# A change to a kernel

A Trainium2 kernel in raw Bass. Each change is traced through the code before it is run; then its result is given, and at the end why.

## The inputs

The reference program's inputs, by name, type and shape:

~~~text
x: float32 [16, 64, 256]
ctx_1024: float32 [16, 1601, 256]
L0_xattn_Wq: float32 [256, 256]
L0_xattn_bq: float32 [256]
L0_xattn_Wk: float32 [256, 256]
L0_xattn_bk: float32 [256]
L0_xattn_Wv: float32 [256, 256]
L0_xattn_bv: float32 [256]
L0_xattn_Wo: float32 [256, 256]
L0_xattn_bo: float32 [256]
L0_xattn_w1: float32 [64, 3]
L0_xattn_b1: float32 [64]
L0_xattn_w2: float32 [64, 64]
L0_xattn_b2: float32 [64]
L0_xattn_w3: float32 [1, 64]
L0_xattn_b3: float32 [1]
L0_attn_ln_g: float32 [256]
L0_attn_ln_b: float32 [256]
L0_attn_mix_w: float32 [256, 1, 3]
L0_attn_mix_b: float32 [256]
L0_attn_Wi: float32 [256, 256]
L0_attn_bi: float32 [256]
L0_attn_Wsin: float32 [256, 64]
L0_attn_bsin: float32 [64]
L0_attn_Wd: float32 [256, 64]
L0_attn_bd: float32 [64]
L0_attn_Wsel: float32 [256, 64]
L0_attn_bsel: float32 [64]
L0_attn_Wso: float32 [64, 256]
L0_attn_bso: float32 [256]
L0_attn_Wg: float32 [256, 256]
L0_attn_bg: float32 [256]
L0_attn_Wout: float32 [256, 256]
L0_attn_bout: float32 [256]
L0_ffn_w_gate: float32 [704, 256]
L0_ffn_w_up: float32 [704, 256]
L0_ffn_w_down: float32 [256, 704]
~~~

## The kernel

This version passes the check below. Parts that the changes do not touch are left out, as marked.

~~~python
from contextlib import ExitStack
import concourse.bass as bass
from concourse import mybir
ALU = mybir.AluOpType
ACT = mybir.ActivationFunctionType
AX = mybir.AxisListType
F32 = mybir.dt.float32
F32R = mybir.dt.float32r
I32 = mybir.dt.int32
P = 128
B = 16
SQ = 64
D = 256
DB = D // P
NTOK = B * SQ
TILES = NTOK // P
H = 16
HD = D // H
SK = 1601
NPAIR = H // 2
PPB = NPAIR // DB
QT4 = H // 4
RT = P // PPB
CH = [(0, 400), (400, 400), (800, 400), (1200, 401)]
NCH = len(CH)
CW = max(w for _, w in CH)
KTILES = (SK + P - 1) // P
KLAST = SK - (KTILES - 1) * P
KEVEN = KLAST + KLAST % 2
GW = 4 * P
S1U = NCH * NPAIR
VU = (KTILES + 1) // 2
S2U = VU * PPB
DH = 64
SD = 64
FF = 704
FT = (FF + P - 1) // P
FLAST = FF - (FT - 1) * P
FC = FF // 2
QB = 16
EPS = 1e-5
NPR = 5
VR = D + D // 2
NKF = 2
LOG_T_MAX = 2.302585092994046
LOG_T_MIN = -LOG_T_MAX
STEPS = S1U
HALF = P // 2
def before(u):
    return (u - 3, 0) if u >= 3 else ((S1U - 3, S1U - 2, S1U - 1)[(u + 1) % 3], 1)
def unit1(u):
    return u // NPAIR, S1_P[u]
PJ_PLAN = [(1, ("k", 4, 0)), (3, ("v", 4, 0)), (5, ("k", 5, 0)), (9, ("v", 5, 0)), (11, ("k", 6, 0)),
           (12, ("v", 6, 0)), (13, ("m",)), (17, ("k", 0, 1)), (19, ("v", 0, 1)), (21, ("k", 1, 1)), (23, ("v", 1, 1)),
           (25, ("k", 2, 1)), (27, ("v", 2, 1)), (29, ("k", 3, 1)), (31, ("v", 3, 1))]
N_M = sum(w[0] == "m" for _, w in PJ_PLAN)
N_OLD = sum(w[0] != "m" and w[-1] == 0 for _, w in PJ_PLAN)
N_NEW = len(PJ_PLAN) - N_M - N_OLD
CTX_AT = {1: (5, 0), 9: (6, 0), 11: (0, 1), 15: (1, 1), 20: (2, 1), 24: (3, 1), 28: (4, 1)}
UNTIL = [(lo + w - 1) // (2 * P) for lo, w in CH]
S2_IDLE = (38, 39)
S2_AT = [s for s in range(14, 14 + S2U + 2) if s not in S2_IDLE]
S1_P = [0, 1, 2, 3, 4, 5, 6, 7, 2, 3, 0, 1, 4, 5, 6, 7] + 2 * list(range(NPAIR))
STATS_AT = [1, 3, 8, 10]
MLP_AT = {5: 0, 6: 1, 7: 2}
N_MLP = len(MLP_AT)
W_AT, GELU_AT, C_AT = 2, 5, 9
FIN_AT = [14, 15]
QUERIES_AT = 22
COL = {}
for _n, _w in [("bq", 2), ("bk", 2), ("bv", 2), ("b1", 1), ("b2", 1), ("b3", 1), ("ln_g", 2), ("ln_b", 2),
               ("mix_w", 6), ("mix_b", 2), ("bi", 2), ("bsin", 1), ("bd", 1), ("bsel", 1), ("bso", 2), ("bg", 2)]:
    COL[_n] = sum(w for _, w in COL.values()), _w
NCOL = sum(w for _, w in COL.values())
NCST = 4
QN, QN_HEAD = 10, 6
WQ_CALLS = 6
WT_USES = 9
TL_USES = 15
NCONST, NLATE = 5 + 2 + 16, 8
SC_DIFF, SC_SUMS, SC_VAR, SC_CLIP, SC_N = 2, 7, 15, 16, 22
FIN_PV, FIN_RCP, FIN_N = 4, 6, 8
SETUP_KV = 6 * DB
SETUP_HALVES = SETUP_KV + 4
SETUP_MV = SETUP_LN = SETUP_HALVES + 2 * TILES
SETUP_ALL = SETUP_LN + TILES + DB + 3 + 3
WQ_SLOT = {0: {6: 0, 12: 1, 18: 2, 24: 3}, 1: {10: 4, 16: 5}}
W_SLOT = {1: {12: 0, 14: 1, 16: 2, 18: 3, 21: 4, 24: 5}, 2: {12: 6, 14: 7, 16: 8}}
T_AT = {"wo": 20, "h_t": 26, "state": 29, "u": 31, "g": 33, "y": 42, "out": 44, "x_t": 51, "gate0": 53, "up0": 55,
        "gate1": 57, "up1": 60, "h_t0": 75, "h_t1": 77, "down": 78}
LN_AT = [22, 24, 46]
X1_AT, Z_AT = 25, 43
QUANT_AT = {LN_AT[2] + 1: (0, range(0, 4), range(0, 5)), LN_AT[2] + 2: (0, range(5, 7), range(5, 10)),
            T_AT["up1"] + 2: (1, range(0, 2), range(0, 2)), T_AT["up1"] + 3: (1, range(2, 4), range(2, 5)),
            68: (1, range(5, 7), range(5, 10))}
QUANT_POOL_AT = {LN_AT[2] + 1: (0, range(4, 5)), LN_AT[2] + 2: (0, range(7, 10)), T_AT["up1"] + 3: (1, range(4, 5)),
                 68: (1, range(7, 10))}
TD_STEPS = ["x1a", "bn2", "ag2", "xin", "bn3", "ag3", "h0", "c1g0", "c1g1", "c2g0", "c2g1", "c3g0", "c3g1", "dec",
            "dec2", "drive", "selh", "zero", "scan", "ss", "gg", "y0", "y1", "x2a", "bn4", "ag4", "xn4", "gate0", "up0",
            "gate1", "up1", "outs"]
TD = {n: i for i, n in enumerate(TD_STEPS)}
TD_N = len(TD_STEPS)
TA_STEPS = ["ht0", "ht1", "xst", "dec", "sel", "u0", "u1", "g0", "g1", "xq", "th0", "th1", "hq0", "hq1"]
TA = {n: i for i, n in enumerate(TA_STEPS)}
TA_N = len(TA_STEPS)
TG_STEPS = ["xt", "var2", "rstd2", "var3", "rstd3", "x1", "base", "zm", "zt", "var4", "rstd4"]
TG = {n: i for i, n in enumerate(TG_STEPS)}
TG_N = len(TG_STEPS)
class Slot:
    def __init__(self, it, r, b=None, back=0):
        self.it, self.r, self.b, self.back = it, r, b, back
        self.first = 1 if b is None else 0
        self.par = r % 2
        self.tail = b is None or 3 <= b <= B + 2
        self.last = None
        if back == 0 and r == 1 and (b is None or 5 <= b <= B + 3):
            self.last = Slot(it, r, b, 1)
    def lin(self, k, c=0):
        return self.it * (2 * k) + (2 * k * self.first + k * self.r + c)
    def tile(self, k, c=0):
        return self.it * k + (c - k + k * self.first - k * self.back)
    def prev(self):
        if self.b is None:
            return Slot(self.it, self.r - 1)
        return Slot((self.b - 2) // 2, 1 + (self.b - 2) % 2, self.b - 1)
    def unit(self, step, lag):
        return (self, step - lag) if step >= lag else (self.prev(), STEPS + step - lag)
    def second(self, step, lag):
        at, s = (step - lag, self)
        if at < S2_AT[0]:
            at, s = STEPS + at, self.prev()
        return s, (S2_AT.index(at) if at in S2_AT else S2U)
    def td(self, name):
        return self.tile(TD_N, 1 if name is None else TD[name] + 2)
    def ta(self, name):
        return self.tile(TA_N, TA[name] + 1)
    def tg(self, name):
        return self.tile(TG_N, TG[name] + 1)
    def quant_alone(self):
        return self.b is not None and self.b >= B + 2
    def tl(self, use):
        return self.tile(TL_USES, use + 1)
    def qc(self, call):
        return self.tile(2 * QN, QN * (WQ_CALLS + call + 1))
    def q32(self, off):
        return self.it * 128 + 128 * ((self.r + off) // 2 + 1 + self.first)
    def context_at(self, step):
        return step in CTX_AT and self.has(*((-1, B - 2) if CTX_AT[step][1] else (0, B - 1)))
    def place(self, w, off):
        return (self.par + off + w) % NKF
    def has(self, lo, hi):
        return self.b is None or lo <= self.b <= hi
    def pj(self, n):
        if self.b is None:
            return self.lin(N_M + N_OLD + N_NEW, N_NEW + N_OLD + N_NEW - (N_M + N_OLD + N_NEW) + n)
        full = N_M + N_OLD + N_NEW
        if self.b == -1:
            return n
        if self.b == 0:
            return N_NEW + n
        if self.b <= B - 1:
            return N_NEW + N_OLD + N_NEW + full * (self.b - 1) + n
        return N_NEW + N_OLD + N_NEW + full * (B - 2) + N_M + N_OLD + n
    def after(self, what):
        return next(use + 1 for _, use, w in self.plan() if w == what)
    def plan(self):
        got = []
        for step, what in PJ_PLAN:
            if what[0] == "m":
                ok = self.has(1, B)
            elif what[-1] == 0:
                ok = self.has(0, B - 1)
            else:
                ok = self.has(-1, B - 2)
            if ok:
                got.append((step, self.pj(len(got)), what))
        return got
def need(eng, sem, value):
    if isinstance(value, int) and value <= 0:
        return
    eng.wait_ge(sem, value)
def run(eng, slot):
    for b in (-1, 0, 1, 2, 3, 4):
        slot(Slot((b - 1) // 2, 1 + (b - 1) % 2, b))
    with eng.bass.Fori(1, B // 2 - 2, engines=(eng.engine,), hint_back_edge=True) as it:
        slot(Slot(it, 1))
        slot(Slot(it, 2))
    for b in range(B - 1, B + 4):
        slot(Slot((b - 1) // 2, 1 + (b - 1) % 2, b))
def build(nc, t, q_dram, out):
    ctx = ExitStack()
    with ctx:
        def sb(name, shape, dt=F32):
            return ctx.enter_context(nc.sbuf_tensor(name, shape, dt))
        def ps(name):
            return ctx.enter_context(nc.psum_tensor(name, [P, 512], F32))
        def sem(name):
            return ctx.enter_context(nc.semaphore(name))
# ... lines 199 to 222 left out
        cr = sb("cr", [P, NKF, 2, DB, 2 * P], F32R)
        kt = [sb(f"kt{i}", [P, DB, SK + 2]) for i in range(2)]
        vt = [sb(f"vt{i}", [P, KTILES * VR]) for i in range(2)]
        xs = xn = vt[1][:, 0:TILES * D].rearrange("p (a b) -> p a b", b=D)
        xnt = kt[1][:, :, 0:NTOK]
        def vblocks(i):
            return vt[i][:, :].rearrange("p (k n) -> p k n", n=3 * HD)
        def vhead(i, k, m, g, r, j):
            at = VR * k + 3 * HD * (4 * g + 2 * (r // 2) + j) + HD * (r % 2)
            return vt[i][0:m, at:at + 2 * HD]
        qbd = [sb(f"qbd{i}", [P, DB, P]) for i in range(2)]
        q2bd = [sb(f"q2bd{i}", [P, DB, P]) for i in range(2)]
# ... lines 235 to 262 left out
        def part(n):
            taken[0] += n
            return late[:, taken[0] - n:taken[0]]
# ... lines 266 to 279 left out
        pvp = ps("pvp")
        pjp = ps("pjp")
        tlp = ps("tlp")
        kv_in, x_in, consts_in = (sem(n) for n in ("kv_in", "x_in", "consts_in"))
# ... lines 284 to 295 left out
        s1_full, s1_max, s1_exp, s1_sum = (sem(n) for n in ("s1_full", "s1_max", "s1_exp", "s1_sum"))
        pj_full, pj_free = sem("pj_full"), sem("pj_free")
        ks_part, ks_ready = sem("ks_part"), sem("ks_ready")
        mlp_full, mlp_free = sem("mlp_full"), sem("mlp_free")
# ... lines 300 to 311 left out
        def col(name, k=0, n=P):
            return cols[0:n, COL[name][0] + k:COL[name][0] + k + 1]
# ... lines 314 to 318 left out
            def wide(x):
                return x.unsqueeze(2).to_broadcast([P, nb, QB])
# ... lines 321 to 345 left out
        def blocks16(v):
            return v.rearrange("p (a b) -> p a b", b=QB)
        def hidden_rows(call):
            v = (xn4, hb)[call]
            return blocks16(v[:, :]), v.shape[1] // QB
        def weight_rows(call):
            if call < 4:
                v = (gate_raw, up_raw)[call // 2][:, 3 * (call % 2):3 * (call % 2) + 3, :].rearrange("p a b -> p (a b)")
            else:
                v = down_raw[:, call - 4, :]
            return blocks16(v), v.shape[1] // QB, QN * call
        block = ctx.enter_context(nc.Block())
        def bank_of(s, what):
            return tlp if s.b == -1 and what[0] == "v" else pjp
        def span(start, size):
            return slice(start, start + size) if isinstance(start, int) else bass.ds(start, size)
        @block.sync
        def _(sp):
            def rowblocks(name):
                return t[name].rearrange("(c p) n -> p c n", p=P)
            def load_context(w, batch):
                lo = 2 * P * w
                n = min(2 * P, SK - lo)
                sp.dma_start(stage[:, w, :, 0:n], t["ctx"][batch, :, lo:lo + n]
                             .rearrange("a (c p) k -> p (a c) k", p=P)).then_inc(ctx_in[w], 16)
# ... lines 371 to 389 left out
            for q in range(8):
# ... lines 391 to 393 left out
                sp.dma_start(wo[rows_, :, :], order[g, i, a, :, :, :]).then_inc(consts_in, 16)
                sp.dma_start(bvs[rows_, :, :], bias[i, a, :, :, lo:lo + DB]).then_inc(consts_in, 16)
            sp.wait_ge(setup_act, 8)
            sp.dma_start(q_dram.rearrange("(g p) n -> p g n", p=P), qt).then_inc(q_out, 16)
            sp.wait_ge(q_out, 16)
            def load_queries(par, start):
                src = q_dram[:, span(start, SQ)].rearrange("(g r d) n -> r d g n", g=DB, d=HD)
                for r in range(2 * PPB):
                    i = r % 2
                    sp.dma_start(qbd[par][HD * r:HD * r + HD, :, SQ * i:SQ * i + SQ], src[r, :, :, :]
                                 ).then_inc(q_in[par], 16)
            sp.wait_ge(q_zero, 1)
            load_queries(0, 0)
            def slot(s):
                if s.tail and s.r == 1:
# ... lines 409 to 411 left out
                    sp.dma_start(xt[:, :], t["x"][span(s.tile(P), P), :]).then_inc(xt_in, 16)
# ... lines 413 to 421 left out
                if s.last:
                    need(sp, td, s.last.td("outs"))
                    sp.dma_start(out[span(s.last.tile(P), P), :], outs[:, :]).then_inc(out_done, 16)
# ... lines 425 to 437 left out
        def _(pe):
            pe.wait_ge(setup, SETUP_KV)
            def queries():
                pe.wait_ge(x_in, 16 * 4)
                banks = [s1p[0], s1p[1], s1p[2], s2p[0]]
                for k in range(4):
                    g, half = k % 2, k // 2
                    pe.wait_ge(setup, SETUP_LN + 4 * (half + 1))
                    for j in range(4):
                        mm = nc.tensor.transpose(banks[k][:, P * j:P * j + P], xn[:, 4 * half + j, P * g:P * g + P],
                                                 ident[:, :])
                    mm.then_inc(setup_pe, 1)
                for k in range(4):
                    g, half = k % 2, k // 2
                    pe.wait_ge(setup_act, 4)
                    for d in range(DB):
                        mm = nc.tensor.matmul(banks[k][:, :], wq[:, d, P * g:P * g + P],
                                              xnt[:, d, 512 * half:512 * half + 512], start=(d == 0), stop=(d == DB - 1))
                    mm.then_inc(setup_pe, 1)
                pe.wait_ge(setup_act, 8)
                pe.wait_ge(consts_in, 16 * NCONST)
                pe.wait_ge(setup, SETUP_ALL)
            def project(s, use, what):
                if what[0] == "m":
                    need(pe, s2_exp, s.lin(S2U, -S2U))
                    need(pe, sc, s.lin(SC_N, 0))
                    for g in range(DB):
                        mm = nc.tensor.matmul(s2p[1][:, P * g:P * g + P], sx[:, g, :], ident[:, :], start=True, stop=True)
                    mm.then_inc(pj_full, 1)
                    return
                need(pe, pj_free, use - 1 if s.b == -1 else use)
                _, w, off = what
                bank = bank_of(s, what)
                need(pe, ctx_lo, s.lin(VU, VU * off + w + 1))
                parts = [(0, 0, 0), (0, 0, 1), (0, 1, 0), (0, 1, 1), (1, 0, 0), (1, 0, 1)]
                c = cr[:, s.place(w, off), :, :, :]
                if what[0] == "k":
                    n = 2 * P if w < VU - 1 else KEVEN
                    for g in range(DB):
                        for cp, wp, d in parts:
                            mm = nc.tensor.matmul(bank[:, 2 * P * g:2 * P * g + n], wkv[:, 0, wp, d, P * g:P * g + P],
                                                  c[:, cp, d, 0:n], start=(cp + wp + d == 0),
                                                  stop=((cp, d) == (1, 1)))
                else:
                    for j in range(min(2, KTILES - 2 * w)):
                        m = P if 2 * w + j < KTILES - 1 else KLAST
                        for cp, wp, d in parts:
                            mm = nc.tensor.matmul(bank[0:m, D * j:D * j + D], c[:, cp, d, P * j:P * j + m],
                                                  wkv[:, 1, wp, d, :], start=(cp + wp + d == 0),
                                                  stop=((cp, d) == (1, 1)))
                mm.then_inc(pj_full, 1)
            def temperature(s, n):
                need(pe, mlp_free, s.lin(N_MLP, n - N_MLP))
# ... lines 491 to 522 left out
            def unit2(v):
                k = 2 * (v // PPB)
                return k, (S1_P[S2_AT[v] % STEPS] + 2) % PPB, [min(P, SK - P * (k + i)) for i in range(min(2, KTILES - k))]
            def scores2(s, units):
# ... lines 527 to 536 left out
                for i in range(len(unit2(units[0])[2])):
                    for g in range(DB):
                        for v in units:
# ... lines 540 to 543 left out
                            mm = nc.tensor.matmul(s2p[v % 2][0:ms[i], at:at + P],
                                                  kt[1 - s.par][rows, g, lo:lo + ms[i]], q2bd[1 - s.par][rows, g, :],
                                                  start=False, stop=True, skip_group_check=True)
                            if i == len(ms) - 1 and g == DB - 1:
                                mm.then_inc(s2_full, 1)
            def values(s, v):
                k, r, ms = unit2(v)
                if v == 0:
                    need(pe, vt_ones, 2)
                    need(pe, fin_c, s.lin(FIN_N, FIN_PV - 2 * FIN_N))
                need(pe, s2_exp, s.lin(S2U, v + 1 - S2U))
                for i in range(len(ms)):
                    for g in range(DB):
                        for j in range(2):
                            q = 2 * g + j
                            at = P * (DB * i + g) + SQ * j
                            mm = nc.tensor.matmul(pvp[32 * q:32 * q + 32, SQ * r:SQ * r + SQ],
                                                  vhead(1 - s.par, k + i, ms[i], g, r, j),
                                                  pring[0:ms[i], v % NPR, at:at + SQ],
                                                  start=(v == 0 and i == 0), stop=(k + i == KTILES - 1),
                                                  skip_group_check=True)
# ... lines 565 to 588 left out
            def tail(s, pos, now):
                def blocks(w, rhs):
                    for g in range(DB):
                        for d in range(DB):
                            last = nc.tensor.matmul(tlp[:, P * g:P * g + P], w[:, d, P * g:P * g + P], rhs[:, d, :],
                                                    start=(d == 0), stop=(d == DB - 1))
                    return last
                if pos == T_AT["wo"]:
                    need(pe, fin_c, s.lin(FIN_N, -FIN_N))
                    pe.wait_ge(wt_out, WT_USES)
                    need(pe, td, s.td(None))
                    if s.has(1, B):
                        need(pe, mlp_free, s.lin(N_MLP, 0))
                    for g in range(DB):
# ... lines 603 to 621 left out
                elif pos == T_AT["y"]:
                    need(pe, td, s.td("ss"))
                    if now.has(1, B):
                        need(pe, mlp_free, now.lin(N_MLP, 0))
                    else:
# ... lines 627 to 654 left out
                elif pos in (T_AT["h_t0"], T_AT["h_t1"]):
                    c = 0 if pos == T_AT["h_t0"] else 1
                    if c == 0:
                        need(pe, qc, s.qc(1))
                        if now.has(1, B):
                            need(pe, mlp_free, now.lin(N_MLP, 0))
                    else:
# ... lines 662 to 675 left out
            def slot(s):
                plan = {step: (use, what) for step, use, what in s.plan()}
                for step in range(STEPS):
                    if s.b == -1 and step == QUERIES_AT:
                        queries()
                    if step % 2 == 0:
                        if s.has(0, B - 1):
                            scores(s, step)
                            scores(s, step + 1)
                        s_, v = s.second(step, 0)
                        if s_.has(1, B) and v < S2U:
                            scores2(s_, (v, v + 1))
                        if step in MLP_AT and s.has(1, B):
                            temperature(s, MLP_AT[step])
                        s_, v = s.second(step, 2)
                        if s_.has(1, B) and v < S2U:
                            values(s_, v)
                            values(s_, v + 1)
                    if step in plan:
                        project(s, *plan[step])
                    if step % 2 == 1 and step in MLP_AT and s.has(1, B):
                        temperature(s, MLP_AT[step])
                    if s.b in W_SLOT and step in W_SLOT[s.b]:
                        weights(s, W_SLOT[s.b][step])
                    if s.last:
                        tail(s.last, step + 2 * STEPS, s)
                    if s.tail:
                        tail(s, step + STEPS * (s.r - 1), s)
            run(pe, slot)
        @block.scalar
        def _(act):
            def queries():
                banks = [s1p[0], s1p[1], s1p[2], s2p[0]]
                for k in range(4):
                    g, half = k % 2, k // 2
                    act.wait_ge(setup_pe, k + 1)
                    nc.scalar.activation(xnt[:, g, 512 * half:512 * half + 512], banks[k][:, :],
                                         ACT.Identity).then_inc(setup_act, 1)
                act.wait_ge(setup, SETUP_HALVES)
                for k in range(4):
                    g, half = k % 2, k // 2
                    act.wait_ge(setup_pe, 4 + k + 1)
                    nc.scalar.activation(qt[:, g, 512 * half:512 * half + 512], banks[k][:, :], ACT.Identity,
                                         bias=halves[:, 4 + g:5 + g], scale=0.25).then_inc(setup_act, 1)
            def project(s, use, what):
                need(act, pj_full, use + 1)
                if what[0] == "v":
                    _, w, off = what
                    n = PPB * min(2, KTILES - 2 * w)
                    m = P if w < VU - 1 else KLAST
                    bank = bank_of(s, what)
                    nc.scalar.activation(
                        vblocks((s.par + off) % 2)[0:m, 4 * PPB * w:4 * PPB * w + 2 * n, :]
                        .rearrange("p k (a e) -> p k a e", a=3)[:, :, 0::2, :],
                        bank[0:m, 0:n * 4 * HD].rearrange("p (k a e) -> p k a e", a=2, e=HD),
                        ACT.Identity).then_inc(pj_free, 1)
                    return
                if what[0] == "m":
                    nc.scalar.activation(shrow[:, :, :].rearrange("p a b -> p (a b)"), s2p[1][:, 0:DB * P],
                                         ACT.Identity).then_inc(pj_free, 1)
                    return
                _, w, off = what
                m = 2 * P if w < VU - 1 else KLAST
                lo = 2 * P * w
                nc.scalar.activation(kt[(s.par + off) % 2][:, :, lo:lo + m],
                                     pjp[:, :].rearrange("p (g k) -> p g k", g=DB)[:, :, 0:m],
                                     ACT.Identity).then_inc(pj_free, 1)
            def gelu(s, n):
                need(act, mlp_full, s.lin(N_MLP, n + 1 - N_MLP))
                nc.scalar.activation(hid[:, n, :], tlp[0:DH, 0:H], ACT.Gelu,
                                     bias=col("b1" if n == 0 else "b2", 0, DH)).then_inc(mlp_free, 1)
            def split_context(s, w, off):
                need(act, ctx_in[w], s.lin(16, 16 * off + 16))
                if w < NKF:
                    need(act, pj_full, s.after(("v", VU + w - NKF, 0)) if s.has(0, B) else 0)
                elif ("v", w - NKF, off) in [what for _, _, what in s.plan()]:
                    need(act, pj_full, s.after(("v", w - NKF, off)))
                else:
                    need(act, pj_full, s.prev().after(("v", w - NKF, 1)))
                n = 2 * P if w < VU - 1 else KEVEN
                nc.scalar.activation(cr[:, s.place(w, off), 0, :, 0:n], stage[:, w, :, 0:n],
                                     ACT.Identity).then_inc(ctx_hi, 1)
            def exp1(s, u):
                c, p = unit1(u)
                w = CH[c][1]
                need(act, s1_max, s.lin(S1U, u + 1))
                was, back = before(u)
                need(act, s1_sum, s.lin(S1U, was + 1 - S1U * back))
                nc.scalar.activation(ering[:, u % 3, 0:w], s1p[u % 3][:, 0:w], ACT.Exp,
                                     bias=negm[s.par][:, p, c:c + 1]).then_inc(s1_exp, 1)
            def exp2(s, v):
                k = v // PPB
                m, n = (P, GW) if k < VU - 1 else (KLAST, GW // 2)
                need(act, s2_full, s.lin(S2U, v + 1 - S2U))
                last = v - NPR if v >= NPR else S2U - 1 - (S2U - 1 - v) % NPR - S2U
                need(act, pv_done, s.lin(S2U, last + 1 - S2U))
                nc.scalar.activation(pring[0:m, v % NPR, 0:n], s2p[v % 2][0:m, 0:n], ACT.Exp).then_inc(s2_exp, 1)
            def weights(use):
                act.wait_ge(wt_full, use + 1)
                if use < 6:
                    dst = (gate_t, up_t)[use // 3]
                    lo = 2 * P * (use % 3)
                    w = min(2 * P, FF - lo)
                    nc.scalar.activation(dst[:, :, lo:lo + w],
                                         tlp[:, :].rearrange("p (d n) -> p d n", d=DB)[:, :, 0:w],
                                         ACT.Identity).then_inc(wt_out, 1)
# ... lines 782 to 789 left out
            def tail(s, pos, now):
                if pos == T_AT["h_t"] + 1:
                    need(act, tl_full, s.tl(1))
                    for g in range(DB):
                        nc.scalar.activation(ht[:, g, :, 1:SQ + 1],
                                             tlp[:, P * g:P * g + P].rearrange("p (b n) -> p b n", b=2), ACT.Identity,
                                             bias=col("ln_b", g), scale=col("ln_g", g)).then_inc(ta, 1)
                elif pos == T_AT["state"] + 1:
                    need(act, tl_full, s.tl(2))
                    for k, (b, sc_) in enumerate(((col("bsin", 0, SD), 1.0), (halves[0:SD, 0:1], 0.5),
                                                  (halves[0:SD, 1:2], 0.5))):
                        nc.scalar.activation(sdt[:, k, :], tlp[0:SD, P * k:P * k + P], ACT.Tanh, bias=b,
                                             scale=sc_).then_inc(ta, 1)
                elif pos == T_AT["u"] + 1:
                    need(act, tl_full, s.tl(3))
                    for g in range(DB):
                        nc.scalar.activation(ut[:, g, :], tlp[:, P * g:P * g + P], ACT.Tanh,
                                             bias=col("bi", g)).then_inc(ta, 1)
                elif pos == T_AT["g"] + 1:
                    need(act, tl_full, s.tl(4))
                    for g in range(DB):
                        nc.scalar.activation(gt[:, g, :], tlp[:, P * g:P * g + P], ACT.Tanh,
                                             bias=halves[:, 2 + g:3 + g], scale=0.5).then_inc(ta, 1)
                elif pos == T_AT["x_t"] + 1:
                    need(act, tl_full, s.tl(7))
                    nc.scalar.activation(xqt[:, :, :].rearrange("p a b -> p (a b)"), tlp[:, 0:D],
                                         ACT.Identity).then_inc(ta, 1)
                elif pos in (T_AT["gate0"] + 1, T_AT["gate1"] + 1):
                    c = 0 if pos == T_AT["gate0"] + 1 else 1
                    need(act, tl_full, s.tl(8 + 2 * c))
                    nc.scalar.activation(th[:, :], tlp[:, 0:FC], ACT.Tanh, scale=0.5).then_inc(ta, 1)
                elif pos == T_AT["h_t0"] + 1:
                    need(act, tl_full, s.tl(12))
                    nc.scalar.activation(hqt[:, 0:4, :].rearrange("p a b -> p (a b)"), tlp[:, :],
                                         ACT.Identity).then_inc(ta, 1)
                elif pos == T_AT["h_t1"] + 1:
                    need(act, tl_full, s.tl(13))
                    nc.scalar.activation(hqt[:, 4, :], tlp[:, 0:P], ACT.Identity)
                    nc.scalar.activation(hqt[0:FLAST, 5, :], tlp[0:FLAST, P:2 * P], ACT.Identity).then_inc(ta, 1)
            def slot(s):
                plan = {step: (use, what) for step, use, what in s.plan()}
                for step in range(STEPS):
                    if s.has(1, B) and step == GELU_AT + 1:
                        gelu(s, 1)
                    if s.has(1, B) and step == C_AT:
                        need(act, sc, s.lin(SC_N, SC_CLIP - SC_N))
                        nc.scalar.activation(lt[:, 2, :], lt[:, 1, :], ACT.Exp, scale=-1.0).then_inc(c_ready, 1)
                    s_, v = s.second(step, 1)
                    if s_.has(1, B) and v < S2U:
                        exp2(s_, v)
                    s_, u = s.unit(step, 1)
                    if s_.has(0, B - 1):
                        exp1(s_, u)
                    if s.has(1, B) and step == W_AT:
                        need(act, sc, s.lin(SC_N, SC_DIFF - SC_N))
                        nc.scalar.activation(st[:, 1, :, :], st[:, 0, :, :], ACT.Exp).then_inc(w_ready, 1)
                    s_, at = s.unit(step, 1)
                    uses = {step_: (use, what) for step_, use, what in s_.plan()}
                    if at in uses:
                        project(s_, *uses[at])
                    if s.b == -1 and step == QUERIES_AT:
                        queries()
                    if s.context_at(step):
                        split_context(s, *CTX_AT[step])
                    if s.b in W_SLOT and step - 1 in W_SLOT[s.b]:
                        weights(W_SLOT[s.b][step - 1])
                    if s.last:
                        tail(s.last, step + 2 * STEPS, s)
                    if s.tail:
                        tail(s, step + STEPS * (s.r - 1), s)
                    if s.has(1, B) and step == GELU_AT:
                        gelu(s, 0)
            run(act, slot)
        @block.gpsimd
        def _(pool):
            nc.gpsimd.memset(powh[:, :], -0.5)
            nc.gpsimd.memset(epst[:, :], EPS).then_inc(setup_pool, 1)
            pool.wait_ge(setup_pool, 1)
            pool.wait_ge(setup, SETUP_MV)
            nc.gpsimd.tensor_tensor(rstd[:, :], mv[:, :, 1], epst[:, :], ALU.add).then_inc(setup_pool, 1)
            pool.wait_ge(setup_pool, 2)
            nc.gpsimd.tensor_tensor(rstd[:, :], rstd[:, :], powh[:, :], ALU.pow).then_inc(setup_pool, 1)
            def divide(s):
                need(pool, fin_c, s.lin(FIN_N, FIN_RCP - 2 * FIN_N))
                nc.gpsimd.tensor_tensor(fin[:, 1, :, :], fin[:, 1, :, :], fin[:, 2, :, :], ALU.mult).then_inc(fin_c, 1)
                need(pool, fin_c, s.lin(FIN_N, FIN_RCP + 1 - 2 * FIN_N))
                bv = bvp[:, :].unsqueeze(2).to_broadcast([P, DB, SQ])
                nc.gpsimd.tensor_tensor(attnt[:, :, SQ * s.par:SQ * s.par + SQ], fin[:, 1, :, :], bv,
                                        ALU.add).then_inc(fin_c, 1)
            def tail(s, pos):
                if pos == 0:
                    need(pool, xt_in, s.tile(16, 16))
                    need(pool, out_done, 16)
                    nc.gpsimd.tensor_tensor(xt[:, :], xt[:, :], rows[:, 0, :], ALU.add).then_inc(tg, 1)
                if pos in LN_AT:
                    n = LN_AT.index(pos)
                    need(pool, td, s.td(("ag2", "ag3", "ag4")[n]))
                    nc.gpsimd.tensor_tensor(rstd[:, n:n + 1], mv[:, n, 1:2], epst[:, 0:1], ALU.add).then_inc(tg, 1)
                    need(pool, tg, s.tg(("var2", "var3", "var4")[n]))
                    nc.gpsimd.tensor_tensor(rstd[:, n:n + 1], rstd[:, n:n + 1], powh[:, 0:1], ALU.pow).then_inc(tg, 1)
                if pos == X1_AT:
                    need(pool, td, s.td("xin"))
                    nc.gpsimd.tensor_tensor(x1[:, :], x1[:, :], xin[:, :], ALU.add).then_inc(tg, 1)
                    need(pool, tg, s.tg("x1"))
                    nc.gpsimd.tensor_tensor(x1[:, :], x1[:, :], rows[:, 1, :], ALU.add).then_inc(tg, 1)
                if pos == Z_AT:
                    need(pool, td, s.td("y1"))
                    nc.gpsimd.tensor_tensor(zt[:, :, :], zt[:, :, :], gt[:, :, :], ALU.mult).then_inc(tg, 1)
                    need(pool, tg, s.tg("zm"))
                    nc.gpsimd.tensor_tensor(zt[:, :, :], zt[:, :, :], ut[:, :, :], ALU.add).then_inc(tg, 1)
                if pos in QUANT_POOL_AT and not s.quant_alone():
                    call, ops = QUANT_POOL_AT[pos]
                    quantize(pool, nc.gpsimd, *hidden_rows(call), s.tile(2 * QN, QN * (WQ_CALLS + call)), ops)
            def key_sums(s, use, what):
                _, w, off = what
                m = 2 * P if w < VU - 1 else KLAST
                k = kt[(s.par + off) % 2]
                was = k[:, :, 0:m] if w == 1 else ksum[:, :, 0:m]
                need(pool, pj_free, use + 1)
                need(pool, ks_part, s.lin(VU - 1, (VU - 1) * off + w - 1))
                if w == 1:
                    need(pool, ks_ready, s.lin(1, off))
                nc.gpsimd.tensor_tensor(ksum[:, :, 0:m], was, k[:, :, 2 * P * w:2 * P * w + m],
                                        ALU.add).then_inc(ks_part, 1)
            def slot(s):
                for step in range(STEPS):
                    s_, at = s.unit(step, 2)
                    for at_, use, what in s_.plan():
                        if at_ == at and what[0] == "k" and what[1] > 0:
                            key_sums(s_, use, what)
                    if s.context_at(step - 1):
                        w, off = CTX_AT[step - 1]
                        need(pool, ctx_hi, s.lin(VU, VU * off + w + 1))
                        c = cr[:, s.place(w, off), :, :, :]
                        n = 2 * P if w < VU - 1 else KEVEN
                        nc.gpsimd.tensor_tensor(c[:, 1, :, 0:n], stage[:, w, :, 0:n],
                                                c[:, 0, :, 0:n].bitcast(F32), ALU.subtract).then_inc(ctx_lo, 1)
                    for first, call in WQ_SLOT.get(s.b, {}).items():
                        if 0 < step - first <= (QN - QN_HEAD) // 2:
                            op = QN_HEAD + 2 * (step - first - 1)
                            quantize(pool, nc.gpsimd, *weight_rows(call), range(op, op + 2))
                    if s.has(2, B + 1) and step == FIN_AT[1]:
                        divide(s)
                    if s.last:
                        tail(s.last, step + 2 * STEPS)
                    if s.tail:
                        tail(s, step + STEPS * (s.r - 1))
            run(pool, slot)
        @block.vector
        def _(dve):
            class Chain:
                def __init__(self, sem_, base):
                    self.sem, self.base, self.n = sem_, base, 0
                def __call__(self, ins, wait=True):
                    ins.then_inc(self.sem, 1)
                    self.n += 1
                    if wait:
                        dve.wait_ge(self.sem, self.base + self.n)
# ... lines 948 to 955 left out
            for i, w in enumerate((wk, wv)):
                for d in range(DB):
                    hi, lo, raw = wkv[:, i, 0, d, :], wkv[:, i, 1, d, :], w[:, d, :]
                    if i == 0:
                        c(nc.vector.tensor_copy(hi, raw))
                        c(nc.vector.tensor_tensor(lo, raw, hi.bitcast(F32), ALU.subtract), False)
                    else:
                        for a in range(2):
                            h_, l_ = (x.rearrange("p (k i a e) -> p k i a e", k=H // 4, i=2, a=2)[:, :, :, a, :]
                                      for x in (hi, lo))
                            r_ = raw.rearrange("p (k a i e) -> p k a i e", k=H // 4, a=2, i=2)[:, :, a, :, :]
                            c(nc.vector.tensor_copy(h_, r_))
# ... lines 968 to 995 left out
            for i in range(2):
                c(nc.vector.tensor_copy(kt[i][:, :, SK + 1], bk), False)
            assert c.n == SETUP_ALL
            dve.wait_ge(setup, c.n)
            def weights(call):
                if call == 0:
                    dve.wait_ge(late_in, 16 * NLATE)
                else:
                    dve.wait_ge(qc, QN * call)
                quantize(dve, nc.vector, *weight_rows(call), range(QN_HEAD))
            def maxima(s, u):
                ch, p = unit1(u)
                w = CH[ch][1]
                need(dve, s1_full, s.lin(S1U, u + 1))
                if ch == NCH - 1:
                    nc.vector.tensor_copy(feat[s.par][:, 0:2, p], s1p[u % 3][:, w:w + 2])
                nc.vector.tensor_reduce(negm[s.par][:, p, ch:ch + 1], s1p[u % 3][:, 0:w], AX.X, ALU.max,
                                        negate=True).then_inc(s1_max, 1)
            def sums(s, u):
                ch, p = unit1(u)
                need(dve, s1_exp, s.lin(S1U, u + 1))
                nc.vector.bn_stats(est[:, p, ch, :], ering[:, u % 3, 0:CH[ch][1]]).then_inc(s1_sum, 1)
            def statistics(s, part):
                par = 1 - s.par
                f, nm = feat[par], negm[par]
                count, mean, dev = (est[:, :, :, k::3] for k in range(3))
                def wide(x):
                    return x.unsqueeze(2).to_broadcast([P, NPAIR, NCH])
# ... lines 1024 to 1051 left out
                                                     in1=r8[:, 2, :], op0=ALU.mult, op1=ALU.mult))
                    for i in range(2):
                        c(nc.vector.tensor_scalar(fm[:, 2, i, :], r8[:, 4, :], -1.0 / (SK * (SK - 1)), cst[:, i:i + 1],
                                                  ALU.add, ALU.mult), False)
                    assert SC_SUMS + c.n == SC_VAR
                elif part == 2:
                    need(dve, mlp_full, s.lin(N_MLP, 3 - N_MLP))
                    nc.vector.tensor_scalar(lt[:, 0, :], tlp[:, 0:H], col("b3"), LOG_T_MAX, ALU.add,
                                            ALU.min).then_inc(mlp_free, 1)
                    need(dve, mlp_free, s.lin(N_MLP, 3 - N_MLP))
                    c = Chain(sc, s.lin(SC_N, SC_VAR - SC_N))
                    c(nc.vector.tensor_scalar(lt[:, 1, :], lt[:, 0, :], LOG_T_MIN, None, ALU.max), False)
                    assert SC_VAR + c.n == SC_CLIP
                elif part == 3:
                    c = Chain(sc, s.lin(SC_N, SC_CLIP - SC_N))
                    need(dve, c_ready, s.lin(1, 0))
                    it_ = lt[:, 2, :]
                    c(nc.vector.tensor_tensor(hm[:, :, :], it_.unsqueeze(1).to_broadcast([P, DB, H]),
                                              hmask[:, :, :],
                                              ALU.mult), False)
                    c(nc.vector.tensor_scalar(r8[:, 0, :], lt[:, 2, 0:NPAIR], cst[:, 0:1], None, ALU.mult))
                    c(nc.vector.tensor_reduce(ccol[:, :], hm[:, :, :], AX.X, ALU.add), False)
                    c(nc.vector.scalar_tensor_tensor(out=r8[:, 1, :], in0=lt[:, 2, NPAIR:H], scalar=cst[:, 1:2],
                                                     in1=r8[:, 0, :], op0=ALU.mult, op1=ALU.add))
                    c(nc.vector.scalar_tensor_tensor(
                        out=sx[:, :, 0::RT], in0=f[:, 3, :].rearrange("p (g r) -> p g r", g=DB), scalar=2.0,
                        in1=r8[:, 1, :].rearrange("p (g r) -> p g r", g=DB), op0=ALU.mult, op1=ALU.mult), False)
                    need(dve, s2_full, s.lin(S2U, -2 * S2U))
                    c(nc.vector.scalar_tensor_tensor(out=q2bd[par][:, :, :], in0=qbd[par][:, :, :], scalar=2.0,
                                                     in1=ccol[:, :].unsqueeze(2).to_broadcast([P, DB, P]),
                                                     op0=ALU.mult, op1=ALU.mult), False)
                    assert SC_CLIP + c.n == SC_N
            def key_column(s, what):
                need(dve, ks_part, s.lin(VU - 1, (VU - 1) * (what[-1] + 1)))
                nc.vector.tensor_reduce(kt[(s.par + what[-1]) % 2][:, :, SK], ksum[:, :, :], AX.X,
                                        ALU.add).then_inc(ks_ready, 1)
            def finish(s, part):
                if part == 1:
                    return divide(s)
                need(dve, fin_c, s.lin(FIN_N, -2 * FIN_N))
                c = Chain(fin_c, s.lin(FIN_N, -2 * FIN_N))
                pv = pvp[:, 0:2 * P].rearrange("p (g i q) -> p g i q", g=DB, i=2)
                need(dve, pv_done, s.lin(S2U, -S2U))
                c(nc.vector.tensor_scalar(fin[:, 0, :, :], pv[:, :, 1, :], cst[:, 2:3], None, ALU.mult), False)
                c(nc.vector.tensor_scalar(fin[:, 1, :, :], pv[:, :, 0, :], cst[:, 2:3], None, ALU.mult))
                c(nc.vector.scalar_tensor_tensor(out=fin[:, 0, :, :], in0=pv[:, :, 0, :], scalar=cst[:, 3:4],
                                                 in1=fin[:, 0, :, :], op0=ALU.mult, op1=ALU.add), False)
                c(nc.vector.scalar_tensor_tensor(out=fin[:, 1, :, :], in0=pv[:, :, 1, :], scalar=cst[:, 3:4],
                                                 in1=fin[:, 1, :, :], op0=ALU.mult, op1=ALU.add))
                assert c.n == FIN_PV
            def divide(s):
                c = Chain(fin_c, s.lin(FIN_N, FIN_PV - 2 * FIN_N))
                c(nc.vector.stream_shuffle(fin[:, 2, :, :], fin[:, 0, :, :], [(r + HD) % 32 for r in range(32)]))
                c(nc.vector.reciprocal(fin[:, 2, :, :], fin[:, 2, :, :]), False)
                assert FIN_PV + c.n == FIN_RCP
            def tail(s, pos, now):
                def chain(first):
                    return Chain(td, s.tile(TD_N, TD[first] + 1))
                if pos == T_AT["wo"] + 1:
                    need(dve, tl_full, s.tl(0))
                    c = chain("x1a")
                    need(dve, tg, s.tg("xt"))
                    c(nc.vector.tensor_tensor(x1[:, :], tlp[:, 0:D], xt[:, :], ALU.add))
                    c(nc.vector.bn_stats(bns[:, 0, :], x1[:, :]))
                    nc.vector.memset(idle[:, :], 0.0)
                    c(nc.vector.bn_aggr(mv[:, 0, :], bns[:, 0, :]), False)
                elif pos == LN_AT[0] + 1:
                    need(dve, tg, s.tg("rstd2"))
                    need(dve, td, s.td("ag2"))
                    c = chain("xin")
                    c(nc.vector.tensor_scalar(xin[:, :], x1[:, :], mv[:, 0, 0:1], rstd[:, 0:1], ALU.subtract, ALU.mult))
                    c(nc.vector.bn_stats(bns[:, 1, :], xin[:, :]))
                    nc.vector.memset(idle[:, :], 0.0)
                    c(nc.vector.bn_aggr(mv[:, 1, :], bns[:, 1, :]), False)
                elif pos == LN_AT[1] + 1:
                    need(dve, tg, s.tg("rstd3"))
                    need(dve, td, s.td("ag3"))
                    need(dve, out_done, s.tile(16, 16))
# ... lines 1130 to 1185 left out
                    k = 0 if pos == T_AT["gate0"] + 2 else 1
                    need(dve, ta, s.ta(("th0", "th1")[k]))
                    c = chain(("gate0", "gate1")[k])
                    c(nc.vector.scalar_tensor_tensor(out=hb[:, FC * k:FC * k + FC], in0=th[:, :], scalar=1.0,
                                                     in1=tlp[:, 0:FC], op0=ALU.add, op1=ALU.mult))
                elif pos in (T_AT["up0"] + 1, T_AT["up1"] + 1):
                    k = 0 if pos == T_AT["up0"] + 1 else 1
                    need(dve, tl_full, s.tl(9 + 2 * k))
                    c = chain(("up0", "up1")[k])
                    h_ = hb[:, FC * k:FC * k + FC]
                    c(nc.vector.scalar_tensor_tensor(out=h_, in0=h_, scalar=0.5, in1=tlp[:, 0:FC], op0=ALU.mult,
                                                     op1=ALU.mult))
                elif pos == T_AT["down"] + 1:
                    need(dve, tl_full, s.tl(14))
                    c = chain("outs")
                    c(nc.vector.tensor_tensor(outs[:, :], tlp[:, 0:D], x2[:, :], ALU.add), False)
                if pos in QUANT_AT:
                    call, ops, alone = QUANT_AT[pos]
                    if s.quant_alone():
                        ops = alone
                    if ops[0] == 0:
                        need(dve, td, s.td(("xn4", "up1")[call]))
                    quantize(dve, nc.vector, *hidden_rows(call), s.tile(2 * QN, QN * (WQ_CALLS + call)), ops)
            def slot(s):
                if s.b == -1:
                    dve.wait_ge(setup_pe, 8)
                    for i in range(2):
                        nc.vector.memset(vblocks(i)[:, :, HD:2 * HD], 1.0).then_inc(vt_ones, 1)
                for step in range(STEPS):
                    if s.has(0, B - 1):
                        maxima(s, step)
                    s_, u = s.unit(step, 2)
                    if s_.has(0, B - 1):
                        sums(s_, u)
                    if s.has(1, B) and step in STATS_AT:
                        statistics(s, STATS_AT.index(step))
                    s_, at = s.unit(step, 4)
                    for at_, use, what in s_.plan():
                        if at_ == at and what[0:2] == ("k", VU - 1):
                            key_column(s_, what)
                    if s.has(2, B + 1) and step in FIN_AT:
                        finish(s, FIN_AT.index(step))
                    if s.b in WQ_SLOT and step in WQ_SLOT[s.b]:
                        weights(WQ_SLOT[s.b][step])
                    if s.last:
                        tail(s.last, step + 2 * STEPS, s)
                    if s.tail:
                        tail(s, step + STEPS * (s.r - 1), s)
                if s.b == 2:
                    dve.wait_ge(wt_out, WT_USES)
                    nc.vector.memset(ht[:, :, :, :], 0.0).then_inc(ht_zero, 1)
                    dve.wait_ge(ht_zero, 1)
            run(dve, slot)
def kernel(**inputs):
    import numpy as np
    import concourse.bacc as bacc
    from concourse.bass_utils import run_bass_kernel_spmd
    arrays = layout(inputs, np)
    nc = bacc.Bacc("TRN2", target_bir_lowering=False, num_devices=1)
    t = {n: nc.dram_tensor(f"in_{n}", a.shape, mybir.dt.from_np(a.dtype), kind="ExternalInput").ap()
         for n, a in arrays.items()}
    q_dram = nc.dram_tensor("q_dram", (D, NTOK), F32, kind="Internal").ap()
    out = nc.dram_tensor("out_y", (NTOK, D), F32, kind="ExternalOutput").ap()
    build(nc, t, q_dram, out)
    r = run_bass_kernel_spmd(nc, [{f"in_{n}": a for n, a in arrays.items()}], core_ids=[0])
    return r.results[0]["out_y"].reshape(B, SQ, D)
def layout(inputs, np):
    v = {n: np.asarray(a) for n, a in inputs.items()}
    x_, a_ = "L0_xattn_", "L0_attn_"
    def c(a):
        return np.ascontiguousarray(a)
    def column(a):
        a = a.reshape(-1)
        if a.size == 1:
            return np.broadcast_to(a.reshape(1, 1), (P, 1))
        if a.size < P:
            return np.concatenate([a, np.zeros(P - a.size, a.dtype)]).reshape(P, 1)
        return a.reshape(-1, P).T
# ... lines 1264 to 1294 left out
~~~

## The check

Each version is built for the chip and then run in the instruction-level simulator with its race detector on. The run must end, and the outputs must be finite and agree with the reference within bounds. A version can fail by a data race, a semaphore race, a deadlock, NaN or inf, wrong values, a read of memory that it has not written, or a refusal by the build. The simulator fills memory that was never written with NaN and refuses most reads of bytes that still belong to an earlier tile.

## Change 1, to the kernel above

~~~diff
--- before.py
+++ after.py
@@ -50,7 +50,7 @@
     return (u - 3, 0) if u >= 3 else ((S1U - 3, S1U - 2, S1U - 1)[(u + 1) % 3], 1)
 def unit1(u):
     return u // NPAIR, S1_P[u]
-PJ_PLAN = [(1, ("k", 4, 0)), (3, ("v", 4, 0)), (5, ("k", 5, 0)), (9, ("v", 5, 0)), (11, ("k", 6, 0)),
+PJ_PLAN = [(1, ("k", 4, 0)), (3, ("v", 4, 0)), (5, ("k", 5, 0)), (7, ("v", 5, 0)), (11, ("k", 6, 0)),
            (12, ("v", 6, 0)), (13, ("m",)), (17, ("k", 0, 1)), (19, ("v", 0, 1)), (21, ("k", 1, 1)), (23, ("v", 1, 1)),
            (25, ("k", 2, 1)), (27, ("v", 2, 1)), (29, ("k", 3, 1)), (31, ("v", 3, 1))]
 N_M = sum(w[0] == "m" for _, w in PJ_PLAN)
@@ -60,7 +60,9 @@
 UNTIL = [(lo + w - 1) // (2 * P) for lo, w in CH]
 S2_IDLE = (38, 39)
 S2_AT = [s for s in range(14, 14 + S2U + 2) if s not in S2_IDLE]
+S2_EARLY = S2_AT.index(STEPS + 5)
 S1_P = [0, 1, 2, 3, 4, 5, 6, 7, 2, 3, 0, 1, 4, 5, 6, 7] + 2 * list(range(NPAIR))
+COPY_DVE = ("k", 5, 0)
 STATS_AT = [1, 3, 8, 10]
 MLP_AT = {5: 0, 6: 1, 7: 2}
 N_MLP = len(MLP_AT)
@@ -835,7 +837,7 @@
                         need(act, sc, s.lin(SC_N, SC_CLIP - SC_N))
                         nc.scalar.activation(lt[:, 2, :], lt[:, 1, :], ACT.Exp, scale=-1.0).then_inc(c_ready, 1)
                     s_, v = s.second(step, 1)
-                    if s_.has(1, B) and v < S2U:
+                    if s_.has(1, B) and v < S2U and v != S2_EARLY:
                         exp2(s_, v)
                     s_, u = s.unit(step, 1)
                     if s_.has(0, B - 1):
@@ -845,7 +847,7 @@
                         nc.scalar.activation(st[:, 1, :, :], st[:, 0, :, :], ACT.Exp).then_inc(w_ready, 1)
                     s_, at = s.unit(step, 1)
                     uses = {step_: (use, what) for step_, use, what in s_.plan()}
-                    if at in uses:
+                    if at in uses and uses[at][1] != COPY_DVE:
                         project(s_, *uses[at])
                     if s.b == -1 and step == QUERIES_AT:
                         queries()
@@ -857,6 +859,8 @@
                         tail(s.last, step + 2 * STEPS, s)
                     if s.tail:
                         tail(s, step + STEPS * (s.r - 1), s)
+                    if step == GELU_AT and s.prev().has(1, B):
+                        exp2(s.prev(), S2_EARLY)
                     if s.has(1, B) and step == GELU_AT:
                         gelu(s, 0)
             run(act, slot)
@@ -1085,6 +1089,12 @@
                 need(dve, ks_part, s.lin(VU - 1, (VU - 1) * (what[-1] + 1)))
                 nc.vector.tensor_reduce(kt[(s.par + what[-1]) % 2][:, :, SK], ksum[:, :, :], AX.X,
                                         ALU.add).then_inc(ks_ready, 1)
+            def key_copy(s, use, what):
+                _, w, off = what
+                lo = 2 * P * w
+                need(dve, pj_full, use + 1)
+                nc.vector.tensor_copy(kt[(s.par + off) % 2][:, :, lo:lo + 2 * P],
+                                      pjp[:, :].rearrange("p (g k) -> p g k", g=DB)).then_inc(pj_free, 1)
             def finish(s, part):
                 if part == 1:
                     return divide(s)
@@ -1219,6 +1229,10 @@
                         sums(s_, u)
                     if s.has(1, B) and step in STATS_AT:
                         statistics(s, STATS_AT.index(step))
+                    s_, at = s.unit(step, 1)
+                    for at_, use, what in s_.plan():
+                        if at_ == at and what == COPY_DVE:
+                            key_copy(s_, use, what)
                     s_, at = s.unit(step, 4)
                     for at_, use, what in s_.plan():
                         if at_ == at and what[0:2] == ("k", VU - 1):
~~~

### Trace

1. Hunks in the diff's order.
 - `PJ_PLAN`: `("v", 5, 0)` moves from step 9 to step 7. It touches `pjp`, `pj_full`, `pj_free`, `vt` and `cr`.
 - New `S2_EARLY = S2_AT.index(STEPS + 5)` and `COPY_DVE = ("k", 5, 0)`.
 - ACT `slot`: the regular `exp2` skips `S2_EARLY`. It touches `s2p[1]`, `pring`, `s2_full`, `pv_done` and `s2_exp`.
 - ACT `slot`: `project` skips `COPY_DVE`.
 - ACT `slot`: at step `GELU_AT` = 5, after the tails and before `gelu(s, 0)`, `exp2(s.prev(), S2_EARLY)` runs.
 - DVE: new `key_copy`, `pjp` to `kt[...][:, :, lo:lo + 2 * P]`, waiting on `pj_full` and incrementing `pj_free`.
 - DVE `slot`: `key_copy` is called through `s.unit(step, 1)`, after `statistics` and before `key_column`.

2. Constants. KTILES = 13, VU = 7, S2U = 28. `S2_AT` is 14..37 and 40..43, giving 28 entries. Step 37 is index 23, so `S2_EARLY` = 23. In ACT, `second(step, 1)` gives 23 only where step - 1 = 5, that is step 6 with `s_ = s.prev()`. One call is removed at step 6 and one is added at the end of step 5.

3. Does the added `exp2` run for the same batches? The old guard was `s_.has(1, B)` with `s_ = s.prev()`; the new guard is `s.prev().has(1, B)`. Slot b = -1 has prev -2: no call. b = 1 has prev 0: none. b = 2 has prev 1: call. In the loop, `Slot(it, 1).prev()` is `Slot(it, 0)` with b None: call. b = 17 has prev 16: call; b = 18: none. The set is identical, and `lin` receives the same Slot object.

4. Order on ACT. `exp2(22)` runs at step 5 (at = 36), 23 at the end of step 5, and 24 at step 9 (at = 40). Increments of `s2_exp` therefore keep their unit order, and `values` waits for v+1 as a count correctly.

5. Can `exp2(23)` block at step 5? It waits for `s2_full` at unit 24, from `scores2(s_, (22, 23))` at PE step 4 (`second(4, 0)`: at = 36). It waits for `pv_done` with last = 18, at count 19; `values(18)` is at PE step 2 (at = 32). Both precede PE step 5. `gelu(s, 0)` comes after it, and `temperature(s, 0)` sits at PE step 5, so nothing earlier on PE needs that gelu in this slot. ACT tails at positions 5, 37 and 69 have no branch.

6. `s2p[1]` and `pring` slot 3. The next PE writer of `s2p[1]` is `scores2(24, 25)` at PE step 8. Its waits are in the left-out part of `scores2`, but the read moved earlier with the count unchanged. `pring` slot 23 % 5 = 3 was last read by `values(18)`, which the `pv_done` wait covers.

7. Operands of `key_copy`. The source is `pjp` [128, 512] viewed as [128, 2, 256]. The destination is `kt` columns 1280..1535 of both groups, [128, 2, 256]. w = 5 < VU - 1, so the whole 256 is right, equal to what ACT copied. It is fp32 from PSUM to SBUF on VectorE with one PSUM input; by the Trainium skill's PSUM page VectorE may read PSUM at any dtype. Columns end at 1536 < SK, so the columns SK and SK+1 are untouched. `xnt` covers only 0..1023.

8. Who still reads `kt` columns 1280..1535 when DVE overwrites them? Slot s writes `kt[s.par]`; the second stage of `s.prev()` reads `kt[1 - prev.par]`, the same buffer. Units v = 20..23 have k = 10, exactly these columns. The last, `scores2(22, 23)`, is issued at PE step 4; the k5 projection follows at PE step 5. ACT formerly also passed an `s2_full` wait for unit 23 before this write, and DVE has none. Is `pj_full` enough? The Trainium skill's TensorE page states that matmuls start and complete in program order, so `need(dve, pj_full, use + 1)` implies the earlier reads ended. First-stage reads of batch b-2 are older on the same queue.

9. Pool reads the same columns in `key_sums` for batch b-2. DVE itself waited in `key_column` for the full count `(VU - 1) * (what[-1] + 1)` on `ks_part` for that batch. That orders Pool's read before this DVE write. Pool's current read at step 7 waits `pj_free >= use + 1`, which is now the DVE increment on the copy itself. The earlier writer of these columns is DVE too, since no other plan entry has w = 5 for "k".

10. `pj_free` now has two incrementers. Let k5 have use n. PE issues k5 after `pj_free >= n`, so ACT's copy of v4 has incremented. DVE increments n+1 only after k5's `pj_full`. PE issues v5 after `pj_free >= n+1`, and ACT can increment for v5 only after `pj_full >= n+2`. A chain PE, DVE, PE, ACT orders all the increments. The exception `use - 1 if s.b == -1` cannot meet k5: off 0 needs `has(0, B - 1)`. The "m" entry, which does not wait on `pj_free`, follows v6, and both copies are ACT's in order. The wait values have one meaning each.

11. Do the exclusion and the addition match on every slot? ACT and DVE both use `unit(step, 1)`, so each k5 is handled at step 6 of its own slot: b = 0, a loop slot, and b = 15. b = -1 and b >= 16 plan no k5. At step 0 the DVE loop looks at `prev` with at = 31, which is not k5. Exactly one copy happens per k5.

12. v5 at PE step 7. The plan order is still k4, v4, k5, v5, k6, v6, m, so `pj` and `after` numbers do not change. It reads `cr` place (par + 5) % 2, filled for k5; `ctx_lo` count 6 is the one k5 waited for. `split_context(0, 1)` at ACT step 11 reuses that place after `("v", 5, 0)`; v5 only finishes earlier. `split_context(6, 0)` at step 9 waits for v4 and uses the other place.

13. v5's ACT copy at step 8 overwrites `vt` tiles 10 and 11. Their old readers are `values` for v = 20..23; the last pair is at PE step 6 (at = 36, lag 2). v5 matmuls follow at step 7, so `pj_full` covers them by PE completion order. Had v5 been placed before step 6 the old tiles would have been lost; step 7 is just after. Both `values(22)` and `values(23)` precede it in the text of `slot`.

14. Circular wait through the new DVE dependency? PE 7 (v5) needs DVE 6 `key_copy`. DVE 6 first needs `maxima(6)`, whose scores are at PE 6, and `sums(4)`, whose `exp1(4)` is at ACT 5. ACT 5's new wait needs PE 4; its gelu needs PE 5. PE 6 needs `s2_exp` 24 from ACT 5 and gelu 0 from ACT 5. ACT 6 `gelu(1)` needs PE 6. DVE 8 `statistics` part 2 needs `mlp_full` 3 from PE 7, after v5, whose need is DVE 6. ACT 8 needs PE 7. All edges point backward in steps. No DVE tail branch is visible at 6, 38 or 70; QUANT positions are 47, 48, 62, 63 and 68.

15. PSUM bank `pjp`: DVE reads it between `pj_full` of k5 and `pj_free`. PE rewrites only after the increment, and ACT reads next only after v5. No two engines meet in the bank.

16. Left-out parts of `scores`, `scores2`, `temperature` and `statistics` are not judged; counts they can use from printed semaphores keep their meaning.

17. Weighing: no fault was found. The riskiest new access is the DVE write of `kt` columns 1280..1535 against `scores2(22, 23)`; `need(dve, pj_full, use + 1)` with in-order matmul completion closes it. The forecast is that the version passes.

Verdict before the run: it passes the check (chance of passing: 90 in 100).

### Result

The version passed the check. It also gave the right result on a Trainium2 chip.

## Why change 1 passed

A near version deadlocked:

~~~text
DeadlockException: Deadlock detected!
simulate(): machine quiescent with 59 timeline(s) still parked — deadlock:
  core 0 I-11955: parked on SemWait { wait: SyncWait { sync_type: semaphore, id: 138, ant_name: Some("pv_done"), wait_mode: sem_ge_imm, wait_value: Some(448), wait_reg: None }, receive_overhead_ns: 7 }
  core 0 I-474: parked on SemWait { wait: SyncWait { sync_type: semaphore, id: 145, ant_name: Some("td"), wait_mode: sem_ge_imm, wait_value: Some(225), wait_reg: None }, receive_overhead_ns: 0 }
[cut]
~~~

From that version to this one:

~~~diff
--- before.py
+++ after.py
@@ -860,7 +860,7 @@
                     if s.tail:
                         tail(s, step + STEPS * (s.r - 1), s)
+                    if step == GELU_AT and s.prev().has(1, B):
+                        exp2(s.prev(), S2_EARLY)
                     if s.has(1, B) and step == GELU_AT:
-                        if s.prev().has(1, B):
-                            exp2(s.prev(), S2_EARLY)
                         gelu(s, 0)
             run(act, slot)
~~~

The easiest place to break is the end of the pipeline. The regular `exp2` loop now skips unit 23, so the added call is the only one that supplies it, and batch 16's unit 23 is due in slot b = 17. There `s.has(1, B)` is false, but `s.prev().has(1, B)` is true. Because the added `if` stands outside `if s.has(1, B) and step == GELU_AT:`, the call still runs.

The near version nested it under `s.has(1, B)`, so batch 16 never got `exp2(23)`. `values(23)` then needs `s2_exp` at 7*56 + 56 + 24 - 28 = 444, and only 443 increments come. The next one, from `exp2(24)`, needs `scores2(24, 25)`, which PE issues at step 8, behind the blocked step 6.

`finish` in slot 17 waits for `pv_done` at 16*28 = 448, the value printed for I-11955. I-474's `td` 225 is likely sync's `need(sp, td, s.last.td("outs"))`: 8*32 + 33 - 32 - 32 = 225, whose increment stands behind the stuck `finish` on DVE. The deciding rule comes from the code: every skipped unit needs its replacement in the same slots.

The DVE copy is safe because `need(dve, pj_full, use + 1)` follows the older key reads on PE, and a skill page gives in-order matmul completion.

The trace in hindsight. The forecast was right. Step 3 decided it: it compared the old guard with the new one and named b = 17, the exact slot the near version lost. Steps 4 and 5 closed the order and the waits of the moved call.

Step 14 is false in "All edges point backward in steps". `gelu(s, 0)` at ACT 5 needs PE 5, `gelu(s, 1)` at ACT 6 needs PE 6, and `maxima` at DVE 6 needs PE 6. These are same-step edges; they close no cycle, since PE 6 needs only ACT 5 among the edges listed.

Steps 6 and 16 leave the waits inside `scores2`, `scores` and `statistics` open; the result settles that they neither race nor block in the simulator, and the chip run gave the right result.

To carry over. When one unit of a lagged stage is skipped in the regular loop and issued elsewhere, check that the new guard tests the batch that owns the unit, here `s.prev()`, and trace the drain slot after the last batch.
